# Style-modulated normalised attention with skip path and int8 quantised output product

A Trainium2 kernel in raw Bass, and a series of changes to it. Each change is traced through the code, then its result is given.

The kernel runs a prologue and then one step per batch item; each step but the first and the last overlaps attention for item t, preparation of item t + 1 and the output stage of item t - 1. PE fills scores, o_acc and three rotating banks of work; the scalar engine computes the exponentials and some copies, the vector engine evacuates most work banks, and the GPSIMD engine adds the residual and stores all items but the last. Every use of a work bank outside the row maxima has a number: PE raises work_ready when the bank is filled and waits on work_freed before it rewrites one. Semaphore counts per item order most other buffers, and run_steps gives each engine the same sequence of steps. A flag computed from a score bound selects between fixed shift rows and shift rows made from the row maxima.

## The inputs

The reference program's inputs, by name, type and shape:

~~~text
x: float32 [8, 512, 256]
cond_2048: float32 [8, 512]
L0_cond_q_weight: float32 [256, 256]
L0_cond_k_weight: float32 [256, 256]
L0_cond_v_weight: float32 [256, 256]
L0_cond_w_weight: float32 [256, 256]
L0_cond_u_weight: float32 [256, 256]
L0_ffn_rhs: float32 [256, 256]
~~~

## The kernel

This version passes the check below. Parts that the changes do not touch are left out, as marked.

~~~python
from contextlib import ExitStack
import concourse.bass as bass
from concourse import mybir
F32 = mybir.dt.float32
F32R = mybir.dt.float32r
BF16 = mybir.dt.bfloat16
I32 = mybir.dt.int32
ALU = mybir.AluOpType
ACT = mybir.ActivationFunctionType
AX = mybir.AxisListType
P = 128
INT8_MAX = 127.0
BF16_ONES = 0x803F80 / 2.0 ** 23
MAGIC = 1.5 * 2.0 ** 23
EPS_NORM, EPS_DEMOD, EPS_AMAX = 1e-5, 1e-8, 1e-12
SAFE_SCORE = 60.0
Q_PARTS = (0, 0, 0, 1, 1, 2)
K_PARTS = (2, 0, 1, 1, 0, 0)
UPPER_BITS = -4096
PART_PRODUCTS = ((0, 0), (0, 1), (1, 0))
WQ, WK, WV, WW, WU = range(5)
class Tally:
    def __init__(self, sem):
        self.sem, self.base, self.count = sem, 0, 0
    def value(self):
        return self.base + self.count
    def loop(self, index, per_turn):
        self.start, self.per_turn = self.value(), per_turn
        self.base, self.count = index * per_turn + self.start, 0
    def end_loop(self, turns):
        assert self.count == self.per_turn, (self.count, self.per_turn)
        self.base, self.count = self.start + turns * self.per_turn, 0
def adaln_ffn_kernel(nc, x, cond, wq, wk, wv, ww, wu, rhs, out):
    B, S, H = x.shape
    NH, D = 16, H // 16
    KT = S // P
    HC = H // P
    G = NH // 4
    HG = P // D
    NB = len(Q_PARTS)
    BIAS = NB * D
    ROWS = BIAS + 3
    DV = 32
    ROUNDS = G * KT
    UNITS = 2 * ROUNDS
    SETUP_USES, ROW_USES, RHS_USES, A_USES, Z_USES = 7, 2, 3, 12, 12
    STEP_USES = A_USES + Z_USES
    NW = 3
    M_USES = NH * KT + 1
    STACK = 2 * NB * 16
    no_shift_dram = nc.dram_tensor("no_shift_dram", (3, NH, S), BF16).ap()
    rows_dram = nc.dram_tensor("rows_dram", (B, 3, H), F32).ap()
    ctx = ExitStack()
    with ctx:
        def sb(name, shape, dt=F32):
            return ctx.enter_context(nc.sbuf_tensor(name, shape, dt))
        def sem(name):
            return ctx.enter_context(nc.semaphore(name))
# ... lines 59 to 129 left out
        scores = ctx.enter_context(nc.psum_tensor("scores", [P, 4, S], F32))
        o_acc = ctx.enter_context(nc.psum_tensor("o_acc", [P, S], F32))
        work = ctx.enter_context(nc.psum_tensor("work", [P, NW, S], F32))
        w_loaded = [sem(f"w_loaded{m}") for m in range(5)]
        rhs_loaded, wv_loaded, cond_loaded = sem("rhs_loaded"), sem("wv_loaded"), sem("cond_loaded")
        rows_stored, rows_loaded, style_loaded = sem("rows_stored"), sem("rows_loaded"), sem("style_loaded")
        x_loaded, res_loaded, pool_stored = sem("x_loaded"), sem("res_loaded"), sem("pool_stored")
        stack_loaded = [sem(f"stack_loaded{g}") for g in range(HC)]
        shift_loaded = sem("shift_loaded")
        pool_setup, const_ready = sem("pool_setup"), sem("const_ready")
        demod_summed, root_ready, demod_ready = sem("demod_summed"), sem("root_ready"), sem("demod_ready")
        wt_ready, w_sq_ready, rhs_ready, ones_ready = sem("wt_ready"), sem("w_sq_ready"), sem("rhs_ready"), sem("ones_ready")
        cols_ready, demod_rows_ready = sem("cols_ready"), sem("demod_rows_ready")
        work_ready, work_freed = sem("work_ready"), sem("work_freed")
        col_ready, xs_ready, wvs_ready, wd_ready = sem("col_ready"), sem("xs_ready"), sem("wvs_ready"), sem("wd_ready")
        var_ready, rstd_ready, xn_ready, xt_ready = sem("var_ready"), sem("rstd_ready"), sem("xn_ready"), sem("xt_ready")
        hi_ready, mid_ready, low_ready = sem("hi_ready"), sem("mid_ready"), sem("low_ready")
        squares_ready, norms_summed, norms_ready = sem("squares_ready"), sem("norms_summed"), sem("norms_ready")
        flag_ready, fold_ready, v_ready = sem("flag_ready"), sem("fold_ready"), sem("v_ready")
        m_ready, m_freed = sem("m_ready"), sem("m_freed")
        shift_ready, last_stored = sem("shift_ready"), sem("last_stored")
        k_split, inverse_ready, demod_step = sem("k_split"), sem("inverse_ready"), sem("demod_step")
        st_ready, exp_done, pv_done, o_saved = sem("st_ready"), sem("exp_done"), sem("pv_done"), sem("o_saved")
        on_ready, ot_ready, yq_ready, yqt_ready = sem("on_ready"), sem("ot_ready"), sem("yq_ready"), sem("yqt_ready")
# ... lines 154 to 156 left out
        FULL = ([("on", q) for q in range(KT)] + [("ot", i) for i in range(2)] + [("xt", c) for c in range(HC)]
# ... lines 158 to 160 left out
        A_KINDS = ("xt", "fold", "q", "k", "bound", "v")
        assert len(FULL) == STEP_USES + ROW_USES + RHS_USES
        def uses(has_a, has_z, prologue=False):
            def kept(kind):
                own = {"rows": prologue, "rhs": not prologue and not has_z}
                return own[kind] if kind in own else has_a if kind in A_KINDS else has_z
            return {u: n for n, u in enumerate([u for u in FULL if kept(u[0])])}
        def uses_before(t):
            return t * STEP_USES + (FIRST_STEP + A_USES + RHS_USES - STEP_USES)
        FIRST_STEP = SETUP_USES + A_USES + ROW_USES
        PAIRS = (B - 2) // 2
        def run_steps(eng, step, tally=None, per_turn=0):
            step(None, 0, has_a=True, has_z=False, base=SETUP_USES, bank=SETUP_USES, prologue=True)
            step(0, 0, has_a=True, has_z=False, base=FIRST_STEP, bank=FIRST_STEP)
            with eng.Fori(0, PAIRS) as pair:
                if tally is not None:
                    tally.loop(pair, per_turn)
                for odd in range(2):
                    t = pair * 2 + (1 + odd)
                    step(t, (1 + odd) % 2, has_a=True, has_z=True, base=uses_before(t), bank=uses_before(1 + odd))
            if tally is not None:
                tally.end_loop(PAIRS)
            step(B - 1, (B - 1) % 2, has_a=False, has_z=True, base=uses_before(B - 1), bank=uses_before(B - 1))
        LAST_Z = uses_before(B - 1) + Z_USES
        block = ctx.enter_context(nc.Block())
        @block.sync
        def _(sp):
            def load_x(a):
                sp.dma_start(x_sb[:, :, :], x[a].rearrange("(k p) h -> p k h", p=P)).then_inc(x_loaded, 16)
                sp.dma_start(rows[:, 0, :], cond[a, 0:H].partition_broadcast(P)).then_inc(style_loaded, 16)
            def load_rows(a):
                sp.dma_start(rows[:, 1:4, :], rows_dram[a].partition_broadcast(P)).then_inc(rows_loaded, 16)
            sp.sem_inc(res_added, 2)
            for m, w in ((WQ, wq), (WV, wv), (WU, wu)):
                sp.dma_start(w_nat[:, m, :, :], w.rearrange("(c p) i -> p c i", p=P)).then_inc(w_loaded[m], 16)
            load_x(0)
            sp.dma_start(wv_nat[:, :, :], wv.rearrange("(c p) i -> p c i", p=P)).then_inc(wv_loaded, 16)
            sp.wait_ge(demod_rows_ready, 1)
            sp.dma_start(rows_dram[:, :, :], demod_rows[:, :, :]).then_inc(rows_stored, 16)
            sp.wait_ge(rows_stored, 16)
            load_rows(0)
            sp.wait_ge(xt_ready, 2)
            load_x(1)
            sp.wait_ge(pool_stored, 16)
            def wait(semaphore, value):
                sp.wait_ge(semaphore, value)
                sp.sem_inc(spare, 1)
            def step(t, par, has_a, has_z, base, bank, prologue=False):
                a = 0 if prologue else t + 1
                pa = 0 if prologue else 1 - par
                if has_a:
                    if not prologue:
                        wait(v_ready, a * KT)
                        wait(wd_ready, a)
                        if has_z:
                            wait(xt_ready, a * 2)
                            load_x(a)
                        load_rows(a)
                if has_z:
                    z = t - 1
                    wait(res_added, z * 2 + 2)
                    sp.dma_start(x_res[:, :, :], x[z].rearrange("(k p) h -> p k h", p=P)).then_inc(res_loaded, 16)
                if has_a:
                    if not prologue and not (isinstance(t, int) and t == 0):
                        wait(exp_done, t * UNITS)
                    for n in range(4):
                        if n == (2 if prologue else 3):
                            wait(flag_ready, a + 1)
                            small = sp.value_load(flag[0:1, 0:1], min_val=0, max_val=1)
                            with sp.If(small == 1):
                                sp.dma_start(q_stack[BIAS:ROWS, pa, :, :], no_shift_dram[:, :, :]
                                             ).then_inc(shift_loaded, 48)
                            sp.nop()
                        g, is_k = n // 2, n % 2
                        stack, which = (k_stack, K_PARTS) if is_k else (q_stack, Q_PARTS)
                        for part, part_ready in enumerate((hi_ready, mid_ready, low_ready)):
                            wait(part_ready, a * 4 + (n + 1))
                            for j in range(NB):
                                if which[j] == part:
                                    sp.dma_start(stack[j * D:(j + 1) * D, pa, g * HG:(g + 1) * HG, :],
                                                 parts[:, n, part, :]).then_inc(stack_loaded[g], 16)
                    with sp.If(small == 0):
                        wait(shift_ready, a + 1)
                        for j in range(3):
                            sp.dma_start(q_stack[BIAS + j:BIAS + j + 1, pa, :, :], shift[:, j, :]
                                         ).then_inc(shift_loaded, 16)
                    sp.nop()
            run_steps(sp, step)
            sp.wait_ge(res_added, 2 * B)
            sp.dma_start(x_res[:, :, :], x[B - 1].rearrange("(k p) h -> p k h", p=P)).then_inc(res_loaded, 16)
            for i in range(2):
                sp.wait_ge(res_added, 2 * B + i + 1)
                sp.dma_start(out[B - 1, 2 * i * P:2 * (i + 1) * P, :].rearrange("(k p) h -> p k h", p=P),
                             res[:, 2 * i:2 * i + 2, :]).then_inc(last_stored, 16)
            sp.wait_ge(last_stored, 32)
            sp.wait_ge(pool_stored, 16 * B)
        @block.gpsimd
        def _(pool):
# ... lines 259 to 334 left out
            def add_residual(z):
                pool.wait_ge(res_loaded, z * 16 + 16)
                for i in range(2):
                    two = slice(2 * i, 2 * i + 2)
                    pool.wait_ge(res_ready, z * 2 + (i + 1))
                    nc.gpsimd.tensor_tensor(res[:, two, :], res[:, two, :], x_res[:, two, :], ALU.add
                                            ).then_inc(res_added, 1)
            def store(z):
                pool.wait_ge(res_added, z * 2 + 4)
                pool.sem_inc(spare, 1)
                nc.gpsimd.dma_start(out[z].rearrange("(k p) h -> p k h", p=P), res[:, :, :]).then_inc(pool_stored, 16)
            run_steps(pool, step)
            add_residual(B - 1)
        @block.scalar
        def _(act):
            act.dma_start(cond_nat, cond[:, :]).then_inc(cond_loaded, 16)
            for m, w in ((WK, wk), (WW, ww)):
                act.dma_start(w_nat[:, m, :, :], w.rearrange("(c p) i -> p c i", p=P)).then_inc(w_loaded[m], 16)
            act.dma_start(rhs_nat[:, :, :], rhs.rearrange("(c p) o -> p c o", p=P)).then_inc(rhs_loaded, 16)
            for m in range(5):
                act.wait_ge(wt_ready, m + 1)
                nc.scalar.activation(w_sq[:, m, :, :], w_t[m], ACT.Square).then_inc(w_sq_ready, 1)
            act.wait_ge(demod_summed, 1)
            nc.scalar.activation(demod[:, :, :], demod_sum[:, :, :], ACT.Sqrt).then_inc(root_ready, 1)
            def high_part(a, n, base, bank, at, prologue):
                use = at[("k" if n % 2 else "q", n // 2)]
                act.wait_ge(work_ready, base + (use + 1))
                if n % 2 == 0:
                    act.wait_ge(col_ready, a + 1)
                if not prologue:
                    act.wait_ge(stack_loaded[n // 2], a * STACK)
                scale = col_now[:, n // 2:n // 2 + 1] if n % 2 == 0 else 1.0
                nc.scalar.activation(parts[:, n, 0, :], work[:, (bank + use) % NW, :], ACT.Copy,
                                     scale=scale).then_inc(hi_ready, 1)
            def save_o(t, g):
                act.wait_ge(pv_done, t * ROUNDS + KT * (g + 1))
                nc.scalar.activation(o_t[:, g, :], o_acc[:, :], ACT.Copy).then_inc(o_saved, 1)
            def step(t, par, has_a, has_z, base, bank, prologue=False):
                at = uses(has_a, has_z, prologue)
                if prologue:
                    for n in range(4):
                        high_part(0, n, base, bank, at, True)
                    return
                for r in range(ROUNDS):
                    for u in (2 * r, 2 * r + 1):
                        act.wait_ge(st_ready, t * UNITS + (u + 1))
                        if u % 2 == 0 and (r >= 2 or has_z):
                            act.wait_ge(pv_done, t * ROUNDS + (r - 1))
                        pair = 2 * (u % 2)
                        nc.scalar.activation(probs[:, r % 2, pair:pair + 2, :], scores[:, pair:pair + 2, :],
                                             ACT.Exp).then_inc(exp_done, 1)
                    if r % KT == 0 and r > 0:
                        save_o(t, r // KT - 1)
                    if r == 0 and has_z:
                        save_o(t - 1, G - 1)
                    if has_a and 7 <= r <= 10:
                        high_part(t + 1, r - 7, base, bank, at, False)
            run_steps(act, step)
            save_o(B - 1, G - 1)
        @block.vector
        def _(dve):
            chain = Tally(dve_step)
            def link(instruction):
                instruction.then_inc(dve_step, 1)
                chain.count += 1
                dve.wait_ge(dve_step, chain.value())
            def use_wait(n):
                dve.wait_ge(work_ready, n + 1)
            def bank_of(n):
                return work[:, n % NW, :]
            def split(hi, lo, value):
                top = upper[:, :] if len(hi.shape) == 2 else upper[:, :].rearrange("p (c o) -> p c o", c=HC)
                link(nc.vector.tensor_scalar(top.bitcast(I32), value.bitcast(I32), UPPER_BITS, None, ALU.bitwise_and))
                nc.vector.tensor_copy(hi, top)
                link(nc.vector.tensor_tensor(lo, value, top, ALU.subtract))
            def modulate_and_measure(a):
                dve.wait_ge(x_loaded, a * 16 + 16)
                dve.wait_ge(style_loaded, a * 16 + 16)
                link(nc.vector.tensor_tensor(x_sb[:, :, :], x_sb[:, :, :],
                                             rows[:, 0, :].unsqueeze(1).broadcast_to([P, KT, H]), ALU.mult))
                dve.sem_inc(xs_ready, 1)
                for k in range(KT):
                    last = nc.vector.bn_stats(stats[:, k, :], x_sb[:, k, :])
                link(last)
                dve.sem_inc(spare, 1)
                for k in range(KT):
                    last = nc.vector.bn_aggr(mv[:, k, :], stats[:, k, :])
                link(last)
                nc.vector.tensor_scalar(var_eps[:, :], mv[:, :, 1], EPS_NORM, None, ALU.add).then_inc(var_ready, 1)
            def normalise_x(a):
                dve.wait_ge(rstd_ready, a + 1)
                for k in range(KT):
                    last = nc.vector.tensor_scalar(x_sb[:, k, :], x_sb[:, k, :], mv[:, k, 0:1], rstd[:, k:k + 1],
                                                   ALU.subtract, ALU.mult)
                last.then_inc(xn_ready, 1)
            def demodulation_rows(ready):
                link(nc.vector.tensor_copy(demod_rows[:, 0:2, :],
                                           ready("rows", 0)[0:B, :].rearrange("b (m o) -> b m o", m=2)))
                dve.sem_inc(work_freed, 1)
                link(nc.vector.tensor_copy(demod_rows[:, 2, :], ready("rows", 1)[0:B, 0:H]))
                dve.sem_inc(work_freed, 1)
                dve.sem_inc(demod_rows_ready, 1)
            def right_operand(ready):
# ... lines 438 to 450 left out
                nc.vector.tensor_scalar(rhs_q[:, :, :], ready("rhs", 1).rearrange("p (c o) -> p c o", c=HC), MAGIC, None,
                                        ALU.subtract).then_inc(work_freed, 1)
                nc.vector.tensor_copy(rhs_scale_row[:, :], ready("rhs", 2)[:, 0:H]).then_inc(work_freed, 1)
            link(nc.vector.memset(head_ones[:, :], 0.0))
            dve.wait_ge(const_ready, 2)
# ... lines 456 to 462 left out
            for m in range(5):
                use_wait(1 + m)
                dst = w_t[m].rearrange("p c o -> p (c o)")
                src = bank_of(1 + m)
                if m in (WQ, WK):
                    dst = dst.rearrange("p (k d h) -> p k d h", d=D, h=HG)
                    src = src.rearrange("p (k h d) -> p k d h", d=D, h=HG)
                nc.vector.tensor_copy(dst, src).then_inc(wt_ready, 1)
                dve.wait_ge(wt_ready, m + 1)
                dve.sem_inc(work_freed, 1)
            modulate_and_measure(0)
            split(qk_w[:, 0, WQ, :, :], qk_w[:, 1, WQ, :, :], w_t[WQ])
            normalise_x(0)
            use_wait(6)
            link(nc.vector.tensor_scalar(demod_sum[:, :, :],
                                         bank_of(6)[:, 0:5 * HC * B].rearrange("p (c b) -> p c b", b=B),
                                         EPS_DEMOD, None, ALU.add))
            dve.sem_inc(work_freed, 1)
            dve.sem_inc(demod_summed, 1)
            dve.wait_ge(root_ready, 1)
            nc.vector.reciprocal(demod[:, :, :], demod[:, :, :]).then_inc(inverse_ready, 1)
            def step(t, par, has_a, has_z, base, bank, prologue=False):
# ... lines 485 to 487 left out
                pz = 1 - par
                def ready(kind, n):
                    use = at[(kind, n)]
                    dve.wait_ge(work_ready, base + (use + 1))
                    return work[:, (bank + use) % NW, :]
                def v_and_skip(k):
                    both = ready("v", k)
                    nc.vector.tensor_tensor(v_aug[:, pa, k, :, 0:D], both[:, 0:H].rearrange("p (h d) -> p h d", d=D),
                                            rows[:, 1, :].rearrange("p (h d) -> p h d", d=D), ALU.mult)
                    nc.vector.tensor_tensor(skip[:, pa, k, :], both[:, H:2 * H], rows[:, 3, :], ALU.mult
                                            ).then_inc(v_ready, 1)
                    dve.wait_ge(v_ready, a * KT + (k + 1))
                    dve.sem_inc(work_freed, 1)
                if has_a and not prologue:
                    modulate_and_measure(a)
                if has_z:
                    z_normalise(ready)
                if has_a and not prologue:
                    normalise_x(a)
                if has_z:
                    z_features(ready)
                if has_a:
                    for c in range(HC):
                        split(x_t[:, 0, c, :], x_t[:, 1, c, :], ready("xt", c))
# ... lines 512 to 522 left out
                if has_a:
# ... lines 524 to 527 left out
                    for n in range(4):
# ... lines 529 to 538 left out
                        else:
                            dve.wait_ge(col_ready, a + 1)
                            link(nc.vector.scalar_tensor_tensor(rest[:, n, :], bank_qk, col_now[:, g:g + 1],
                                                                parts[:, n, 0, :], ALU.mult, ALU.subtract))
# ... lines 543 to 556 left out
                                                 ALU.mult))
                    link(nc.vector.tensor_reduce(bound[:, :], norm_prod[:, :, :], AX.XY, ALU.max))
                    if not prologue:
                        dve.wait_ge(m_ready, a * M_USES)
                        dve.wait_ge(shift_loaded, a * 48)
                    nc.vector.tensor_scalar(flag[:, :], bound[:, :], SAFE_SCORE * SAFE_SCORE, None, ALU.is_le
                                            ).then_inc(flag_ready, 1)
                    for k in range(1, KT):
                        v_and_skip(k)
                    row_shift(a)
                if has_z:
                    if has_a:
                        dve.wait_ge(low_ready, a * 4 + 4)
                    z_product(t - 1, ready)
            def row_shift(a):
                dve.wait_ge(flag_ready, a + 1)
                dve.sem_inc(spare, 1)
                small = dve.value_load(flag[0:1, 0:1], min_val=0, max_val=1)
                with dve.If(small == 1):
                    dve.sem_inc(m_freed, M_USES)
                with dve.Else():
                    for k in range(KT):
                        for h in range(NH):
                            n = k * NH + h
                            dve.wait_ge(m_ready, a * M_USES + (n + 1))
                            nc.vector.reduce_max(row_max[:, k, h:h + 1], work[:, n % NW, :], AX.X).then_inc(m_freed, 1)
                    dve.wait_ge(m_ready, a * M_USES + M_USES)
                    m_t = work[0:NH, 0, :]
                    nc.vector.tensor_scalar(shift[:, 0, :], m_t, -1.0, None, ALU.mult)
                    dve.drain()
                    nc.vector.scalar_tensor_tensor(shift_rest[:, :], m_t, -1.0, shift[:, 0, :], ALU.mult, ALU.subtract)
                    dve.drain()
                    nc.vector.tensor_copy(shift[:, 1, :], shift_rest[:, :])
                    dve.drain()
                    nc.vector.tensor_tensor(shift[:, 2, :], shift_rest[:, :], shift[:, 1, :], ALU.subtract
                                            ).then_inc(m_freed, 1)
                    dve.wait_ge(m_freed, a * M_USES + M_USES)
                    dve.sem_inc(spare, 1)
                dve.sem_inc(shift_ready, 1)
            def z_normalise(ready):
                for q in range(KT):
                    o = ready("on", q).rearrange("p (h e) -> p h e", e=DV)
                    link(nc.vector.reciprocal(inv_den[:, q, :], o[:, :, D]))
                    link(nc.vector.tensor_tensor(o_nat[:, q, :].rearrange("p (h d) -> p h d", d=D), o[:, :, 0:D],
                                                 inv_den[:, q, :].unsqueeze(2).broadcast_to([P, NH, D]), ALU.mult))
                    dve.sem_inc(on_ready, 1)
                    dve.sem_inc(work_freed, 1)
            def z_features(ready):
                for i in range(2):
                    link(nc.vector.tensor_copy(o_t2[:, :, 2 * i * P:2 * (i + 1) * P],
                                               ready("ot", i).rearrange("p (c t) -> p c t", c=HC)))
                    dve.sem_inc(ot_ready, 1)
                    dve.sem_inc(work_freed, 1)
            def z_quantise(ready, pz):
                for i in range(2):
                    two = slice(2 * i, 2 * i + 2)
                    y = y_q[:, two, :]
                    link(nc.vector.tensor_tensor(y, ready("y", i).rearrange("p (k o) -> p k o", k=2),
                                                 skip[:, pz, two, :], ALU.add))
                    dve.sem_inc(work_freed, 1)
                    link(nc.vector.tensor_reduce(amax[:, two], y, AX.X, ALU.max, apply_absolute_value=True))
                    link(nc.vector.tensor_scalar(y_scale[:, two], amax[:, two], EPS_AMAX, 1.0 / INT8_MAX,
                                                 ALU.max, ALU.mult))
                    link(nc.vector.reciprocal(y_inv[:, two], y_scale[:, two]))
                    for k in range(2):
                        last = nc.vector.tensor_scalar(y_q[:, 2 * i + k, :], y[:, k, :],
                                                       y_inv[:, 2 * i + k:2 * i + k + 1], -INT8_MAX,
                                                       ALU.mult, ALU.max)
                    link(last)
                    nc.vector.tensor_scalar(y_q[:, two, :], y_q[:, two, :], INT8_MAX, MAGIC, ALU.min, ALU.add
                                            ).then_inc(yq_ready, 1)
            def z_product(z, ready):
                for i in range(2):
                    link(nc.vector.tensor_scalar(y_qt[:, :, 2 * i * P:2 * (i + 1) * P],
                                                 ready("yqt", i).rearrange("p (c t) -> p c t", c=HC), MAGIC, None,
                                                 ALU.subtract))
                    dve.sem_inc(yqt_ready, 1)
                    dve.sem_inc(work_freed, 1)
                dve.wait_ge(pool_stored, z * 16 + 16)
                for i in range(2):
                    bank = ready("ffn", i)
                    for k in range(2):
                        q = 2 * i + k
                        last = nc.vector.scalar_tensor_tensor(res[:, q, :], bank[:, k * H:(k + 1) * H],
                                                              y_scale[:, q:q + 1], rhs_scale_row[:, :],
                                                              ALU.mult, ALU.mult)
                    link(last)
                    dve.sem_inc(work_freed, 1)
                    dve.sem_inc(res_ready, 1)
            run_steps(dve, step, chain, DVE_LINKS)
            at = uses(False, True)
            def ready(kind, n):
                use = at[(kind, n)]
                dve.wait_ge(work_ready, LAST_Z + use + 1)
                return work[:, (LAST_Z + use) % NW, :]
            z_normalise(ready)
            z_features(ready)
            z_quantise(ready, (B - 1) % 2)
            z_product(B - 1, ready)
        @block.tensor
        def _(pe):
            def transpose(dst, src, rows=P):
                return nc.tensor.transpose(dst, src, ident[0:rows, 0:rows])
            def claim(n):
                if n >= NW:
                    pe.wait_ge(work_freed, n - NW + 1)
                return work[:, n % NW, :]
            pe.wait_ge(const_ready, 2)
            pe.wait_ge(cond_loaded, 16)
            bank = claim(0)
            for c in range(2 * HC):
                last = transpose(bank[:, c * B:(c + 1) * B], cond_nat[:, c * P:(c + 1) * P], rows=B)
            last.then_inc(work_ready, 1)
            for m in range(5):
                pe.wait_ge(w_loaded[m], 16)
                bank = claim(1 + m)
                for oc in range(HC):
                    for c in range(HC):
                        last = transpose(bank[:, c * H + oc * P:c * H + (oc + 1) * P],
                                         w_nat[:, m, oc, c * P:(c + 1) * P])
                last.then_inc(work_ready, 1)
            bank = claim(6)
            for m in range(5):
                pe.wait_ge(w_sq_ready, m + 1)
                style = 0 if m <= WV else HC
                for g in range(HC):
                    for c in range(HC):
                        last = nc.tensor.matmul(bank[:, (m * HC + g) * B:(m * HC + g + 1) * B],
                                                w_sq[:, m, c, g * P:(g + 1) * P], cond_sq[:, style + c, :],
                                                start=(c == 0), stop=(c == HC - 1))
            last.then_inc(work_ready, 1)
            def keep_clock():
                for _ in range(4):
                    nc.tensor.matmul(scores[:, 0, 0:P], ones[:, :], ident[:, :], start=True, stop=True)
            def step(t, par, has_a, has_z, base, bank, prologue=False):
                at = uses(has_a, has_z, prologue)
                a = 0 if prologue else t + 1
                pa = 0 if prologue else 1 - par
                def claimed(kind, n):
                    use = at[(kind, n)]
                    pe.wait_ge(work_freed, base + (use - NW + 1))
                    return work[:, (bank + use) % NW, :]
                fills = {}
# ... lines 700 to 711 left out
                for r in range(ROUNDS):
# ... lines 713 to 717 left out
                    if r in fills:
                        fills[r]()
            def demodulation_rows(claimed, fills):
                fills.pop(4)()
                pe.wait_ge(demod_ready, 1)
                for n, ms in enumerate(((WV, WW), (WU,))):
                    bank = claimed("rows", n)
                    for i, m in enumerate(ms):
                        for g in range(HC):
                            last = transpose(bank[0:B, i * H + g * P:i * H + (g + 1) * P], demod[:, m * HC + g, :])
                    last.then_inc(work_ready, 1)
                keep_clock()
            def right_operand_fills(claimed):
                def features_on_free():
                    pe.wait_ge(rhs_loaded, 16)
                    bank = claimed("rhs", 0)
                    for kc in range(HC):
                        for c in range(HC):
                            last = transpose(bank[:, c * H + kc * P:c * H + (kc + 1) * P],
                                             rhs_nat[:, kc, c * P:(c + 1) * P])
                    last.then_inc(work_ready, 1)
                def rounded_back():
                    pe.wait_ge(rhs_ready, 1)
                    bank = claimed("rhs", 1)
                    for c in range(HC):
                        for kc in range(HC):
                            last = transpose(bank[:, kc * H + c * P:kc * H + (c + 1) * P],
                                             rhs_t[:, c, kc * P:(kc + 1) * P])
                    last.then_inc(work_ready, 1)
                    bank = claimed("rhs", 2)
                    for c in range(HC):
                        last = nc.tensor.matmul(bank[:, c * P:(c + 1) * P], ones[:, :], rhs_diag[:, c, :],
                                                start=True, stop=True)
                    last.then_inc(work_ready, 1)
                return {3: features_on_free, 5: rounded_back}
            def scores_of(t, par, r, later):
                g, kt = r // KT, r % KT
                if r == 0:
                    pe.wait_ge(shift_loaded, t * 48 + 48)
                if r % (ROUNDS // HC) == 0:
                    pe.wait_ge(stack_loaded[r // (ROUNDS // HC)], t * STACK + STACK)
                for u in (2 * r, 2 * r + 1):
                    if later or u >= 2:
                        pe.wait_ge(exp_done, t * UNITS + (u - 1))
                    for i in range(2):
                        j = 2 * (u % 2) + i
                        h = 4 * g + j
                        last = nc.tensor.matmul(scores[:, j, :], k_stack[0:ROWS, par, h, kt * P:(kt + 1) * P],
                                                q_stack[0:ROWS, par, h, :], start=True, stop=True)
                    last.then_inc(st_ready, 1)
            def values_of(t, par, r, later):
                g, kt = r // KT, r % KT
                if r == 0:
                    pe.wait_ge(v_ready, t * KT + KT)
                if kt == 0 and (later or g > 0):
                    pe.wait_ge(o_saved, t * G + g)
                pe.wait_ge(exp_done, t * UNITS + 2 * (r + 1))
                for j in range(4):
                    last = nc.tensor.matmul(o_acc[DV * j:DV * (j + 1), :], v_aug[:, par, kt, 4 * g + j, :],
                                            probs[:, r % 2, j, :], start=(kt == 0), stop=(kt == KT - 1))
                last.then_inc(pv_done, 1)
            def a_fills(a, pa, claimed, uses_done, prologue):
                def x_transposed():
                    pe.wait_ge(xn_ready, a + 1)
                    for c in range(HC):
                        bank = claimed("xt", c)
                        for k in range(KT):
                            last = transpose(bank[:, k * P:(k + 1) * P], x_sb[:, k, c * P:(c + 1) * P])
                        last.then_inc(work_ready, 1)
                def projected(kind, g):
                    if kind == "q" and g == 0:
                        pe.wait_ge(xt_ready, a * 2 + 2)
                    bank = claimed(kind, g)
                    if prologue and kind == "k" and g == 0:
# ... lines 792 to 795 left out
                    for n, (lhs, right) in enumerate(operands):
                        last = nc.tensor.matmul(bank, lhs, right, start=(n == 0), stop=(n == len(operands) - 1))
                    last.then_inc(work_ready, 1)
                def skip_matrix():
                    pe.wait_ge(wvs_ready, a + 1)
                    bank = claimed("fold", 0)
                    for hc in range(HC):
                        for c in range(HC):
                            last = nc.tensor.matmul(bank[:, hc * H:(hc + 1) * H], wv_scaled[:, c, hc * P:(hc + 1) * P],
                                                    w_t[WU][:, c, :], start=(c == 0), stop=(c == HC - 1))
                    last.then_inc(work_ready, 1)
                def values(k, done=True):
                    if k == 0:
                        pe.wait_ge(fold_ready, a + 1)
                    bank = claimed("v", k)
                    operands = [(x_t[:, i, c, k * P:(k + 1) * P], vs_w[:, j, c, :])
                                for c in range(HC) for i, j in PART_PRODUCTS]
                    for n, (lhs, right) in enumerate(operands):
                        last = nc.tensor.matmul(bank, lhs, right, start=(n == 0), stop=(n == len(operands) - 1))
                    if done:
                        last.then_inc(work_ready, 1)
                def norms_and_values():
                    pe.wait_ge(squares_ready, a + 1)
                    norms = claimed("bound", 0)
                    for n in range(4):
                        last = nc.tensor.matmul(norms[32 * n:32 * (n + 1), :], head_ones[:, :], squares[:, n, :],
                                                start=True, stop=True)
                    last.then_inc(norms_summed, 1)
                    values(1, done=False)
                    pe.wait_ge(norms_ready, a + 1)
                    last = transpose(norms[0:1, 0:P], norm_max[:, :])
                    last.then_inc(work_ready, 2)
                def values_and_maxima():
                    values(2)
                    values(3)
                    row_maxima(a, pa, uses_done)
# ... lines 832 to 857 left out
            def z_fills(z, pz, claimed):
                def transpose_pair(bank, src, i):
                    for c in range(HC):
                        for k in range(2):
                            last = transpose(bank[:, (2 * c + k) * P:(2 * c + k + 1) * P],
                                             src[:, 2 * i + k, c * P:(c + 1) * P])
                    last.then_inc(work_ready, 1)
                def to_natural(q):
                    if q == 0:
                        pe.wait_ge(o_saved, z * G + G)
                    bank = claimed("on", q)
                    for g in range(G):
                        last = transpose(bank[:, g * P:(g + 1) * P], o_t[:, g, q * P:(q + 1) * P])
                    last.then_inc(work_ready, 1)
                def to_features():
                    for i in range(2):
                        pe.wait_ge(on_ready, z * KT + 2 * (i + 1))
                        transpose_pair(claimed("ot", i), o_nat, i)
                def projected(i):
                    pe.wait_ge(ot_ready, z * 2 + (i + 1))
                    if i == 0:
                        pe.wait_ge(wd_ready, z + 1)
                    bank = claimed("y", i)
                    for k in range(2):
                        tok = slice((2 * i + k) * P, (2 * i + k + 1) * P)
                        operands = [(o_t2[:, c, tok], w_demod[:, pz, c, :]) for c in range(HC)]
                        for n, (lhs, right) in enumerate(operands):
                            last = nc.tensor.matmul(bank[:, k * H:(k + 1) * H], lhs, right, start=(n == 0),
                                                    stop=(n == len(operands) - 1))
                    last.then_inc(work_ready, 1)
                def quantised_transposed():
                    for i in range(2):
                        pe.wait_ge(yq_ready, z * 2 + (i + 1))
                        transpose_pair(claimed("yqt", i), y_q, i)
                def int_product(i):
                    pe.wait_ge(yqt_ready, z * 2 + (i + 1))
                    bank = claimed("ffn", i)
                    for k in range(2):
                        tok = slice((2 * i + k) * P, (2 * i + k + 1) * P)
                        for c in range(HC):
                            last = nc.tensor.matmul(bank[:, k * H:(k + 1) * H], y_qt[:, c, tok], rhs_q[:, c, :],
                                                    start=(c == 0), stop=(c == HC - 1))
                    last.then_inc(work_ready, 1)
                def pair(f, i, j):
                    def both():
                        f(i)
                        f(j)
                    return both
                return {1: pair(to_natural, 0, 1), 2: pair(to_natural, 2, 3), 3: to_features,
                        5: lambda: projected(0), 6: lambda: projected(1), 14: quantised_transposed,
                        15: pair(int_product, 0, 1)}
            run_steps(pe, step)
            values_of(B - 1, (B - 1) % 2, ROUNDS - 1, True)
            at = uses(False, True)
            fills = z_fills(B - 1, (B - 1) % 2, lambda kind, n: claim(LAST_Z + at[(kind, n)]))
            for r in sorted(fills):
                fills[r]()
DVE_LINKS = 80
_INS = ['x', 'cond_2048', 'L0_cond_q_weight', 'L0_cond_k_weight', 'L0_cond_v_weight', 'L0_cond_w_weight',
        'L0_cond_u_weight', 'L0_ffn_rhs']
def kernel(**inputs):
    import numpy as _np
    import concourse.bacc as _bacc
    from concourse import mybir as _mybir
# ... lines 922 to 924 left out
    for name in _INS:
        a = _np.ascontiguousarray(inputs[name])
        arrays[f"in_{name}_dram"] = a
        args.append(nc.dram_tensor(f"in_{name}_dram", a.shape, _mybir.dt.from_np(a.dtype), kind="ExternalInput").ap())
    shape = inputs['x'].shape
    o = nc.dram_tensor("out_0_dram", shape, _mybir.dt.float32, kind="ExternalOutput").ap()
# ... lines 931 to 934 left out
~~~

## The check

Each version is built for the chip and then run in the instruction-level simulator with its race detector on. The run must end, and the outputs must be finite and agree with the reference within bounds. A version can fail by a data race (a PSUM bank conflict among them), a semaphore race, a deadlock, NaN or inf, wrong values, a read of memory that it has not written, or a refusal by the build. The simulator fills memory that was never written with NaN and refuses most reads of bytes that still belong to an earlier tile.

## Change 1, to the kernel above

~~~diff
--- before.py
+++ after.py
@@ -141,7 +141,7 @@
         wt_ready, w_sq_ready, rhs_ready, ones_ready = sem("wt_ready"), sem("w_sq_ready"), sem("rhs_ready"), sem("ones_ready")
         cols_ready, demod_rows_ready = sem("cols_ready"), sem("demod_rows_ready")
         work_ready, work_freed = sem("work_ready"), sem("work_freed")
-        col_ready, xs_ready, wvs_ready, wd_ready = sem("col_ready"), sem("xs_ready"), sem("wvs_ready"), sem("wd_ready")
+        col_ready, wvs_ready, wd_ready = sem("col_ready"), sem("wvs_ready"), sem("wd_ready")
         var_ready, rstd_ready, xn_ready, xt_ready = sem("var_ready"), sem("rstd_ready"), sem("xn_ready"), sem("xt_ready")
         hi_ready, mid_ready, low_ready = sem("hi_ready"), sem("mid_ready"), sem("low_ready")
         squares_ready, norms_summed, norms_ready = sem("squares_ready"), sem("norms_summed"), sem("norms_ready")
@@ -391,6 +391,14 @@
                         high_part(t + 1, r - 7, base, bank, at, False)
             run_steps(act, step)
             save_o(B - 1, G - 1)
+            at = uses(False, True)
+            for kind, dst, done, bias in (("ot", o_t2, ot_ready, 0.0), ("yqt", y_qt, yqt_ready, -MAGIC)):
+                for i in range(2):
+                    use = LAST_Z + at[(kind, i)]
+                    act.wait_ge(work_ready, use + 1)
+                    nc.scalar.activation(dst[:, :, 2 * i * P:2 * (i + 1) * P],
+                                         work[:, use % NW, :].rearrange("p (c t) -> p c t", c=HC), ACT.Copy,
+                                         bias=bias).then_inc(done, 1)
         @block.vector
         def _(dve):
             chain = Tally(dve_step)
@@ -407,12 +415,12 @@
                 link(nc.vector.tensor_scalar(top.bitcast(I32), value.bitcast(I32), UPPER_BITS, None, ALU.bitwise_and))
                 nc.vector.tensor_copy(hi, top)
                 link(nc.vector.tensor_tensor(lo, value, top, ALU.subtract))
-            def modulate_and_measure(a):
+            def modulate(a):
                 dve.wait_ge(x_loaded, a * 16 + 16)
                 dve.wait_ge(style_loaded, a * 16 + 16)
                 link(nc.vector.tensor_tensor(x_sb[:, :, :], x_sb[:, :, :],
                                              rows[:, 0, :].unsqueeze(1).broadcast_to([P, KT, H]), ALU.mult))
-                dve.sem_inc(xs_ready, 1)
+            def measure():
                 for k in range(KT):
                     last = nc.vector.bn_stats(stats[:, k, :], x_sb[:, k, :])
                 link(last)
@@ -470,7 +478,8 @@
                 nc.vector.tensor_copy(dst, src).then_inc(wt_ready, 1)
                 dve.wait_ge(wt_ready, m + 1)
                 dve.sem_inc(work_freed, 1)
-            modulate_and_measure(0)
+            modulate(0)
+            measure()
             split(qk_w[:, 0, WQ, :, :], qk_w[:, 1, WQ, :, :], w_t[WQ])
             normalise_x(0)
             use_wait(6)
@@ -498,8 +507,9 @@
                                             ).then_inc(v_ready, 1)
                     dve.wait_ge(v_ready, a * KT + (k + 1))
                     dve.sem_inc(work_freed, 1)
-                if has_a and not prologue:
-                    modulate_and_measure(a)
+                if has_a and has_z:
+                    modulate(a)
+                    measure()
                 if has_z:
                     z_normalise(ready)
                 if has_a and not prologue:
@@ -563,10 +573,14 @@
                                             ).then_inc(flag_ready, 1)
                     for k in range(1, KT):
                         v_and_skip(k)
+                    if prologue:
+                        modulate(1)
+                        measure()
                     row_shift(a)
                 if has_z:
                     if has_a:
                         dve.wait_ge(low_ready, a * 4 + 4)
+                    z_integers(ready)
                     z_product(t - 1, ready)
             def row_shift(a):
                 dve.wait_ge(flag_ready, a + 1)
@@ -625,13 +639,14 @@
                     link(last)
                     nc.vector.tensor_scalar(y_q[:, two, :], y_q[:, two, :], INT8_MAX, MAGIC, ALU.min, ALU.add
                                             ).then_inc(yq_ready, 1)
-            def z_product(z, ready):
+            def z_integers(ready):
                 for i in range(2):
                     link(nc.vector.tensor_scalar(y_qt[:, :, 2 * i * P:2 * (i + 1) * P],
                                                  ready("yqt", i).rearrange("p (c t) -> p c t", c=HC), MAGIC, None,
                                                  ALU.subtract))
                     dve.sem_inc(yqt_ready, 1)
                     dve.sem_inc(work_freed, 1)
+            def z_product(z, ready):
                 dve.wait_ge(pool_stored, z * 16 + 16)
                 for i in range(2):
                     bank = ready("ffn", i)
@@ -650,7 +665,6 @@
                 dve.wait_ge(work_ready, LAST_Z + use + 1)
                 return work[:, (LAST_Z + use) % NW, :]
             z_normalise(ready)
-            z_features(ready)
             z_quantise(ready, (B - 1) % 2)
             z_product(B - 1, ready)
         @block.tensor
@@ -749,7 +763,7 @@
                         last = nc.tensor.matmul(bank[:, c * P:(c + 1) * P], ones[:, :], rhs_diag[:, c, :],
                                                 start=True, stop=True)
                     last.then_inc(work_ready, 1)
-                return {3: features_on_free, 5: rounded_back}
+                return {3: features_on_free, 6: rounded_back}
             def scores_of(t, par, r, later):
                 g, kt = r // KT, r % KT
                 if r == 0:
@@ -909,7 +923,14 @@
             run_steps(pe, step)
             values_of(B - 1, (B - 1) % 2, ROUNDS - 1, True)
             at = uses(False, True)
-            fills = z_fills(B - 1, (B - 1) % 2, lambda kind, n: claim(LAST_Z + at[(kind, n)]))
+            def last_claimed(kind, n):
+                use = LAST_Z + at[(kind, n)]
+                if kind == "on" and n < NW:
+                    pe.wait_ge(work_freed, use - NW + 1)
+                elif kind == "on":
+                    pe.wait_ge(on_ready, (B - 1) * KT + (n - NW + 1))
+                return work[:, use % NW, :]
+            fills = z_fills(B - 1, (B - 1) % 2, last_claimed)
             for r in sorted(fills):
                 fills[r]()
 DVE_LINKS = 80
~~~

The change measures the second item in the prologue, moves rounded_back to fill 6, has the scalar engine evacuate the last item's ot and yqt banks, and gives the last fills their own claim function. Two things are to be checked: whether each work bank last_claimed returns has been read out before PE rewrites it, and whether modulate(1) overwrites x_sb only after the first item's last read.

`LAST_Z` is `uses_before(B - 1) + Z_USES` = 24B, a multiple of `NW` = 3, so tail use n lies in bank n % 3. PE claims on, ot, y, yqt, ffn as uses 0 to 11. on 0 to 2 wait on `work_freed`; on 3 rewrites on 0 behind `on_ready` (B - 1) * KT + 1. ot 0 and ot 1 rewrite on 1 and on 2 behind +2 and +4; +4 also covers y 0, which rewrites on 3. y 1 and yqt 0 rewrite ot 0 and ot 1 behind `ot_ready` z * 2 + 2, raised by `.then_inc(done, 1)` on ACT's reads. yqt 1 and ffn 0 follow y 0 and y 1 behind `yq_ready`; ffn 1 follows yqt 0 behind `yqt_ready`. Every bank has been read out.

`modulate(1)` waits for `x_loaded` 32, so `load_x(1)` has landed. That load already replaces all of `x_sb` and stays behind `sp.wait_ge(xt_ready, 2)`. DVE has also passed `ready("xt", c)`, whose counts PE raises on its last transposes of `x_sb`. The first item's reads are over.

Verdict: it passes the check.

Result: the version passed the check.

## Change 2, to the kernel above

~~~diff
--- before.py
+++ after.py
@@ -141,7 +141,7 @@
         wt_ready, w_sq_ready, rhs_ready, ones_ready = sem("wt_ready"), sem("w_sq_ready"), sem("rhs_ready"), sem("ones_ready")
         cols_ready, demod_rows_ready = sem("cols_ready"), sem("demod_rows_ready")
         work_ready, work_freed = sem("work_ready"), sem("work_freed")
-        col_ready, xs_ready, wvs_ready, wd_ready = sem("col_ready"), sem("xs_ready"), sem("wvs_ready"), sem("wd_ready")
+        col_ready, wvs_ready, wd_ready = sem("col_ready"), sem("wvs_ready"), sem("wd_ready")
         var_ready, rstd_ready, xn_ready, xt_ready = sem("var_ready"), sem("rstd_ready"), sem("xn_ready"), sem("xt_ready")
         hi_ready, mid_ready, low_ready = sem("hi_ready"), sem("mid_ready"), sem("low_ready")
         squares_ready, norms_summed, norms_ready = sem("squares_ready"), sem("norms_summed"), sem("norms_ready")
@@ -407,12 +407,12 @@
                 link(nc.vector.tensor_scalar(top.bitcast(I32), value.bitcast(I32), UPPER_BITS, None, ALU.bitwise_and))
                 nc.vector.tensor_copy(hi, top)
                 link(nc.vector.tensor_tensor(lo, value, top, ALU.subtract))
-            def modulate_and_measure(a):
+            def modulate(a):
                 dve.wait_ge(x_loaded, a * 16 + 16)
                 dve.wait_ge(style_loaded, a * 16 + 16)
                 link(nc.vector.tensor_tensor(x_sb[:, :, :], x_sb[:, :, :],
                                              rows[:, 0, :].unsqueeze(1).broadcast_to([P, KT, H]), ALU.mult))
-                dve.sem_inc(xs_ready, 1)
+            def measure():
                 for k in range(KT):
                     last = nc.vector.bn_stats(stats[:, k, :], x_sb[:, k, :])
                 link(last)
@@ -470,7 +470,8 @@
                 nc.vector.tensor_copy(dst, src).then_inc(wt_ready, 1)
                 dve.wait_ge(wt_ready, m + 1)
                 dve.sem_inc(work_freed, 1)
-            modulate_and_measure(0)
+            modulate(0)
+            measure()
             split(qk_w[:, 0, WQ, :, :], qk_w[:, 1, WQ, :, :], w_t[WQ])
             normalise_x(0)
             use_wait(6)
@@ -498,8 +499,9 @@
                                             ).then_inc(v_ready, 1)
                     dve.wait_ge(v_ready, a * KT + (k + 1))
                     dve.sem_inc(work_freed, 1)
-                if has_a and not prologue:
-                    modulate_and_measure(a)
+                if has_a and has_z:
+                    modulate(a)
+                    measure()
                 if has_z:
                     z_normalise(ready)
                 if has_a and not prologue:
@@ -563,6 +565,9 @@
                                             ).then_inc(flag_ready, 1)
                     for k in range(1, KT):
                         v_and_skip(k)
+                    if prologue:
+                        modulate(1)
+                        measure()
                     row_shift(a)
                 if has_z:
                     if has_a:
@@ -749,7 +754,7 @@
                         last = nc.tensor.matmul(bank[:, c * P:(c + 1) * P], ones[:, :], rhs_diag[:, c, :],
                                                 start=True, stop=True)
                     last.then_inc(work_ready, 1)
-                return {3: features_on_free, 5: rounded_back}
+                return {3: features_on_free, 6: rounded_back}
             def scores_of(t, par, r, later):
                 g, kt = r // KT, r % KT
                 if r == 0:
~~~

The change splits modulate_and_measure in two, runs both halves for the second item in the prologue before row_shift, drops xs_ready, and moves rounded_back from fill 5 to fill 6. Two things are to be checked: whether x_sb, mv and var_eps are free of first-item readers when the prologue rewrites them, and whether PE's fills still claim work banks in the order uses numbers them.

`modulate(1)` rewrites `x_sb` after `x_loaded` 32, when `load_x(1)` has landed; that load already replaces the buffer, behind `sp.wait_ge(xt_ready, 2)` and ahead of SP's prologue step. DVE has also waited in `ready("xt", c)` for PE's transposes of `x_sb`. These waited for `xn_ready` 1, raised by the last instruction of `normalise_x(0)`, the last reader of `mv`. `normalise_x(0)` began with `rstd_ready` 1, the answer to `var_ready` 1 for `var_eps`. No first-item reader remains.

`rounded_back` moves one round, in step 0, which has no z fills. `z_fills` owns keys 1, 2, 3, 5, 6, 14 and 15. `a_fills` takes no `has_z` argument, and in the pair loop both sets have to live in `fills`, where `fills[r]()` runs one entry per round; so `a_fills` has nothing at 5 or 6. `scores_of` and `values_of` claim no `work` bank. `rhs` 1 and 2 keep their neighbours and their numbers. ACT's rounds before `7 <= r <= 10` wait only on `st_ready` and `pv_done`, so the extra round needs nothing from DVE.

Verdict: it passes the check.

Result: the version passed the check.

## Change 3, to the kernel above

~~~diff
--- before.py
+++ after.py
@@ -199,8 +199,6 @@
             sp.dma_start(rows_dram[:, :, :], demod_rows[:, :, :]).then_inc(rows_stored, 16)
             sp.wait_ge(rows_stored, 16)
             load_rows(0)
-            sp.wait_ge(xt_ready, 2)
-            load_x(1)
             sp.wait_ge(pool_stored, 16)
             def wait(semaphore, value):
                 sp.wait_ge(semaphore, value)
@@ -212,9 +210,8 @@
                     if not prologue:
                         wait(v_ready, a * KT)
                         wait(wd_ready, a)
-                        if has_z:
-                            wait(xt_ready, a * 2)
-                            load_x(a)
+                        wait(xt_ready, a * 2)
+                        load_x(a)
                         load_rows(a)
                 if has_z:
                     z = t - 1
@@ -224,7 +221,7 @@
                     if not prologue and not (isinstance(t, int) and t == 0):
                         wait(exp_done, t * UNITS)
                     for n in range(4):
-                        if n == (2 if prologue else 3):
+                        if n == 3:
                             wait(flag_ready, a + 1)
                             small = sp.value_load(flag[0:1, 0:1], min_val=0, max_val=1)
                             with sp.If(small == 1):
~~~

The change moves the sync engine's load_x(1) from before the prologue into the first regular step, and makes the prologue read flag at n == 3. Two things are to be checked: whether load_x(1) is issued without waiting on anything that needs the second item's x_sb, and whether q_stack's shift rows are complete in every case before scores_of reads them.

SP's prologue waits on counts of item 0: part counts 1 to 4, `flag_ready` 1 and, in one branch, `shift_ready` 1. DVE raises the last two in its prologue, before step 0 calls `modulate_and_measure(1)`. Step 0 on SP then waits for `v_ready` 4, which DVE itself awaits in the prologue's `v_and_skip(3)`; for `wd_ready` 1, the count that `pe.wait_ge(wd_ready, z + 1)` assigns to item 0; and for `xt_ready` 2, behind which the removed lines also issued this load. None belongs to the second item, so DVE's wait for `x_loaded` 32 closes no circle. `load_x(a)` runs once for each a from 1 to B - 1.

At `n == 3` SP reads `flag`, and `small` is set before the second `sp.If`. For 1, one transfer writes `q_stack[BIAS:ROWS, pa, :, :]` and adds 48; for 0, three one-row transfers add 16 each. `scores_of` waits at `r == 0` for `t * 48 + 48` = 48. By the Trainium skill's page "DMA: Bandwidth & Descriptors", the full count means that all data has landed. All three rows are complete in both cases.

Verdict: it passes the check.

Result: the version passed the check.

## Change 4, on top of change 1

~~~diff
--- before.py
+++ after.py
@@ -580,7 +580,6 @@
                 if has_z:
                     if has_a:
                         dve.wait_ge(low_ready, a * 4 + 4)
-                    z_integers(ready)
                     z_product(t - 1, ready)
             def row_shift(a):
                 dve.wait_ge(flag_ready, a + 1)
@@ -639,14 +638,13 @@
                     link(last)
                     nc.vector.tensor_scalar(y_q[:, two, :], y_q[:, two, :], INT8_MAX, MAGIC, ALU.min, ALU.add
                                             ).then_inc(yq_ready, 1)
-            def z_integers(ready):
+            def z_product(z, ready):
                 for i in range(2):
                     link(nc.vector.tensor_scalar(y_qt[:, :, 2 * i * P:2 * (i + 1) * P],
                                                  ready("yqt", i).rearrange("p (c t) -> p c t", c=HC), MAGIC, None,
                                                  ALU.subtract))
                     dve.sem_inc(yqt_ready, 1)
                     dve.sem_inc(work_freed, 1)
-            def z_product(z, ready):
                 dve.wait_ge(pool_stored, z * 16 + 16)
                 for i in range(2):
                     bank = ready("ffn", i)
@@ -665,6 +663,7 @@
                 dve.wait_ge(work_ready, LAST_Z + use + 1)
                 return work[:, (LAST_Z + use) % NW, :]
             z_normalise(ready)
+            z_features(ready)
             z_quantise(ready, (B - 1) % 2)
             z_product(B - 1, ready)
         @block.tensor
~~~

The change folds z_integers back into z_product and calls z_features in the vector engine's tail again, leaving the scalar engine's tail loop as it is. Two things are to be checked: whether all writes to each half of o_t2 and y_qt for the last item are ordered, and whether the ot_ready and yqt_ready counts PE awaits there imply that the data has landed.

`FULL` opens with four `on` and two `ot` entries, so in the tail `at[("ot", 0)]` is 4, and `LAST_Z` is 24B. ACT's loop waits for `work_ready` 24B + 5, reads `work[:, use % NW, :]` with index 1, and writes the first half of `o_t2`. DVE's restored `z_features(ready)` waits in `ready("ot", 0)` for the same 24B + 5, reads the same bank and writes the same half. PE raises that count once and releases both. Around its copy DVE waits only on `work_ready` and its own `dve_step`; ACT waits on nothing of DVE's. The two reads of one 2 KiB bank over 128 partitions are unordered, which the Trainium skill's page "PSUM — Partial Sum Buffer" lists as a collision, reads included. The writes to `o_t2` are unordered too.

`ot_ready` now receives four increments for the last item. The two for half 0 reach `z * 2 + 2`, so PE's wait for half 1 can pass without that half. `y_qt` and `yqt_ready` have the same double producer, but fill 14 follows fill 3, so the `ot` bank is where the race is met first.

Verdict: it fails with a data race.

Result: the version failed with a data race.

~~~text
PsumBankConflict: PSUM bank conflict (core 0): DVE READ(work) and the earlier Activation READ(work) both use PSUM bank 6, partitions 0-31, and nothing orders them: the earlier instruction is Activation instruction #331 and engine DVE is only synchronized with Activation instructions through #330. Two engines may not access one 2048-byte PSUM bank within the same 32-partition quadrant at the same time, reads included and whether or not their bytes overlap (here partitions 0-127 on Activation and 0-127 on DVE): the bank is one single-ported RAM per partition and the hardware does not arbitrate. On trn2 the NEFF runs to completion and NRT reports TRAINIUM_NC_ERROR_TYPE_PSUM_COLLISION (NRT_EXEC_COMPLETED_WITH_ERR, code 1004), a colliding read can return corrupted data and a colliding Activation or DVE write is mostly dropped; measured for every pairing of a PE write, an Activation read or write and a DVE read or write in one block, clean across quadrants and across banks. Order the two with a semaphore wait, or put them on different banks. (neuron-cc's scheduler fences such pairs, in a pass concourse does not run; Tile serializes the accesses to each PSUM bank.)
[cut]
~~~
